# A change to a kernel

A Trainium2 kernel in Tile for eight cores. Each change is traced through the code before it is run; then its result is given, and at the end why.

## The inputs

From the reference program:

~~~python
kernel_name = 'mk_seq_postln_d1_jaxref_r4_906d6c'
~~~

The reference program's inputs, by name, type and shape, before any split over the cores:

~~~text
L0_attn_x: bfloat16 [8, 512, 256]
L0_attn_W_in: bfloat16 [256, 768]
L0_attn_b_in: bfloat16 [768]
L0_attn_short_w: bfloat16 [768, 3]
L0_attn_short_b: bfloat16 [768]
L0_attn_W1: bfloat16 [3, 64]
L0_attn_b1: bfloat16 [64]
L0_attn_f1: bfloat16 [64]
L0_attn_W2: bfloat16 [64, 64]
L0_attn_b2: bfloat16 [64]
L0_attn_f2: bfloat16 [64]
L0_attn_W3: bfloat16 [64, 256]
L0_attn_b3: bfloat16 [256]
L0_attn_filter_bias: bfloat16 [256]
L0_attn_W_out: bfloat16 [256, 256]
L0_attn_b_out: bfloat16 [256]
L0_ffn_gate_w: bfloat16 [16, 256]
L0_ffn_w1: bfloat16 [16, 128, 256]
L0_ffn_w3: bfloat16 [16, 128, 256]
L0_ffn_w2: bfloat16 [16, 256, 128]
L0_ffn_sw1: bfloat16 [128, 256]
L0_ffn_sw3: bfloat16 [128, 256]
L0_ffn_sw2: bfloat16 [256, 128]
~~~

## The kernel

This version passes the check below.

~~~python
import math
import ml_dtypes
import numpy as np
from concourse import mybir, bass
from concourse.libnrt import PhysicalAddress, get_dma_mask_from_physical, logical_to_physical_core_id
A = mybir.ActivationFunctionType
OP = mybir.AluOpType
F32, BF, F16, F32R = mybir.dt.float32, mybir.dt.bfloat16, mybir.dt.float16, mybir.dt.float32r
L, D, H = 512, 256, 128
RND = 12582912.0
TWO_PI = 6.283185
def input_shard_spec():
    s = ("core_a", "core_b", "hbm")
    return {
        "L0_attn_x": (s, None, None),
        "L0_ffn_w1": (s, None, None),
        "L0_ffn_w3": (s, None, None),
        "L0_ffn_w2": (s, None, None),
    }
def _consts():
    k = np.arange(256) + 0.5
    ang = 2 * np.pi * np.outer(np.arange(512), k) / 512
    f = np.concatenate([np.cos(ang), -np.sin(ang)], 1)
    part = lambda a: np.ascontiguousarray(a.reshape(-1, 128, a.shape[1]).transpose(1, 0, 2))
    fa = part(f[:256]).astype(np.float16)
    fb = part(-f[256:]).astype(np.float16)
    inv = part(f[:256].T).astype(np.float16)
    t = np.arange(L, dtype=np.float64) / (L - 1)
    i = np.arange(L, dtype=np.float64)
    ph = 1e-4 * 2 * np.pi * i / L
    pe = np.stack([t, np.cos(ph), -np.sin(ph), np.ones(L)])[:, ::-1] / (2 * np.pi)
    delta = np.abs(np.linspace(math.log(0.01) / 0.3, math.log(0.01) / 1.5, D))
    dec = np.exp(-t[:, None] * delta) * 2.0 ** (4 * (np.arange(L)[:, None] // 128))
    dec = part(dec).astype(np.float16)
    dout = part(np.exp(-delta[:, None] * (1 - t[None, :])) * 16.0).astype(np.float32)
    return dict(
        fa=fa, fb=fb, inv=inv, dec=dec, dout=dout,
        pe=np.ascontiguousarray(pe).astype(np.float32),
        i16=np.eye(128).astype(np.float16),
        ibf=np.eye(128).astype(ml_dtypes.bfloat16),
    )
def kernel(tc, ins, outs):
    nc = tc.nc
    V, S, G, T = nc.vector, nc.scalar, nc.gpsimd, nc.tensor
    I = {k.replace("L0_", ""): v for k, v in ins.items()}
    C = {k: nc.inline_tensor(v, name="c_" + k) for k, v in _consts().items()}
    with tc.tile_pool(name="sb", bufs=1) as sb, \
            tc.tile_pool(name="wk", bufs=3) as wk, \
            tc.tile_pool(name="dr", bufs=1, space=bass.MemoryType.DRAM) as dr, \
            tc.tile_pool(name="ps", bufs=1, space=bass.MemoryType.PSUM) as ps:
        def bank(dt=F32, tag="u", bufs=4):
            return ps.tile([128, 512 if dt in (F32, F32R) else 1024], dt, name="b_" + tag, tag=tag, bufs=bufs)
        fbank = lambda dt=F32: bank(dt, "f", 2)
        mbank = lambda dt=F32: bank(dt, "m", 2)
        mm = lambda out, l, r, st, sp: T.matmul(out, lhsT=l, rhs=r, start=st, stop=sp)
        p3 = lambda ap, n: ap.rearrange("p (a b) -> p a b", a=n)
        def load(eng, name, shape, src, dt=BF, dst=None):
            t_ = sb.tile(shape, dt, name=name)
            eng.dma_start(out=t_[:] if dst is None else dst(t_), in_=src)
            return t_
        def cload(eng, key, shape, dt):
            return load(eng, "k_" + key, shape, C[key][:], dt)
        junk = sb.tile([128, 512], BF, name="junk")
        V.memset(junk[:], 0.0)
        xn = load(nc.sync, "xn", [128, 4, 256], I["attn_x"][0].rearrange("(n p) d -> p n d", p=128))
        ibf = cload(nc.scalar, "ibf", [128, 128], BF)
        pe = sb.tile([128, 512], F32, name="pe")
        V.memset(pe[:], 0.0)
        w1f = sb.tile([128, 64], F32, name="w1f")
        V.memset(w1f[:], 0.0)
        f1b = load(nc.sync, "f1b", [4, 64], I["attn_f1"][:].unsqueeze(0).broadcast_to([4, 64]))
        w1a = load(nc.scalar, "w1a", [4, 64], I["attn_W1"][:], dst=lambda t_: t_[0:3, :])
        G.dma_start(out=w1a[3:4, :], in_=I["attn_b1"][:].unsqueeze(0))
        nc.sync.dma_start(out=pe[0:4, :], in_=C["pe"][:])
        wn = sb.tile([128, 2, 768], BF, name="wn")
        nc.scalar.dma_start(out=wn[:], in_=I["attn_W_in"][:].rearrange("(n p) w -> p n w", p=128))
        prm = sb.tile([6, 640], BF, name="prm")
        nc.sync.dma_start(out=prm[:, 0:384], in_=I["attn_short_w"][:].rearrange("(c p) k -> c (p k)", c=6))
        nc.scalar.dma_start(out=prm[:, 384:512], in_=I["attn_b_in"][:].rearrange("(c p) -> c p", c=6))
        G.dma_start(out=prm[:, 512:640], in_=I["attn_short_b"][:].rearrange("(c p) -> c p", c=6))
        w2a = load(nc.sync, "w2a", [65, 64], I["attn_W2"][:], dst=lambda t_: t_[0:64, :])
        G.dma_start(out=w2a[64:65, :], in_=I["attn_b2"][:].unsqueeze(0))
        sbz = sb.tile([128, 512], BF, name="sbz")
        V.memset(sbz[:], 0.0)
        G.dma_start(out=sbz[0:1, :], in_=I["attn_short_b"][256:768].unsqueeze(0))
        prm2 = sb.tile([2, 256], BF, name="prm2")
        G.dma_start(out=prm2[:, 0:128], in_=I["attn_filter_bias"][:].rearrange("(n p) -> n p", n=2))
        G.dma_start(out=prm2[:, 128:256], in_=I["attn_b_out"][:].rearrange("(n p) -> n p", n=2))
        warm = sb.tile([128, 2], F32, name="warm")
        V.memset(warm[:], 0.0)
        S.activation(warm[:, 1:2], warm[:, 0:1], A.Silu)
        f2b = load(nc.scalar, "f2b", [65, 64], I["attn_f2"][:].unsqueeze(0).broadcast_to([65, 64]))
        dec = cload(nc.sync, "dec", [128, 4, 256], F16)
        i16 = cload(nc.sync, "i16", [128, 128], F16)
        fa = cload(nc.scalar, "fa", [128, 2, 512], F16)
        e1 = load(nc.sync, "e1", [128, 2, 256], I["ffn_w1"][:].rearrange("e h d -> h e d"))
        e3 = load(nc.sync, "e3", [128, 2, 256], I["ffn_w3"][:].rearrange("e h d -> h e d"))
        e2 = load(nc.sync, "e2", [128, 2, 2, 128], I["ffn_w2"][:].rearrange("e (n p) h -> p e n h", p=128))
        w3a = load(G, "w3a", [65, 256], I["attn_W3"][:], F16, dst=lambda t_: t_[0:64, :])
        G.dma_start(out=w3a[64:65, :], in_=I["attn_b3"][:].unsqueeze(0))
        inv = cload(nc.sync, "inv", [128, 4, 256], F16)
        wo_b = load(nc.sync, "wo_b", [128, 2, 256], I["attn_W_out"][:].rearrange("(n p) w -> p n w", p=128))
        dout = cload(nc.sync, "dout", [128, 2, 512], F32)
        fb = cload(nc.sync, "fb", [128, 2, 512], F16)
        gw = load(nc.sync, "gw", [16, 256], I["ffn_gate_w"][:])
        s1 = load(nc.sync, "s1", [128, 256], I["ffn_sw1"][:])
        s3 = load(nc.sync, "s3", [128, 256], I["ffn_sw3"][:])
        s2 = load(nc.sync, "s2", [128, 2, 128], I["ffn_sw2"][:].rearrange("(n p) h -> p n h", p=128))
        ones = sb.tile([128, 128], BF, name="ones")
        V.memset(ones[:], 1.0)
        negh = sb.tile([128, 2], F32, name="negh")
        V.memset(negh[:], -0.5)
        epst = sb.tile([128, 1], F32, name="epst")
        V.memset(epst[:], 1e-5)
        rnd = sb.tile([128, 1], F32, name="rnd")
        V.memset(rnd[:], RND)
        xT = sb.tile([128, 2, 512], F16, name="xT")
        h1a = sb.tile([65, 512], F32, name="h1a")
        V.memset(h1a[64:65, :], 1.0)
        uT = sb.tile([128, 6, 514], F16, name="uT")
        V.memset(uT[:, :, 0:2], 0.0)
        xTb = sb.tile([128, 2, 512], F16, name="xTb")
        h2 = sb.tile([128, 4, 65], F16, name="h2")
        V.memset(h2[:, :, 64:65], 1.0)
        land = sb.tile([128, 8, 4, 256], BF, name="land")
        V.memset(land[:, :, 0, :], 0.0)
        V.tensor_tensor(w1f[0:4, :], w1a[:], f1b[:], OP.mult)
        G.memset(land[:, :, 2, :], 0.0)
        G.memset(land[:, :, 3, :], 0.0)
        def xpose(kc, copy):
            b = mbank(BF)
            for n in range(4):
                T.transpose(b[:, n * 128:n * 128 + 128], xn[:, n, kc * 128:kc * 128 + 128], ibf[:])
            copy(xT[:, kc, :], b[:, 0:512])
        par = sb.tile([128, 34], F32, name="par")
        parh = sb.tile([128, 18], F16, name="parh")
        dg = sb.tile([128, 6, 3, 128], F16, name="dg")
        def params():
            b = mbank(BF)
            for j in range(5):
                src = prm[:, j:384:3] if j < 3 else prm[:, 128 * j:128 * j + 128]
                T.transpose(b[:, 6 * j:6 * j + 6], src, ibf[0:6, 0:6])
            V.tensor_copy(parh[:], b[:, 0:18])
            V.tensor_copy(par[:, 0:30], b[:, 0:30])
        def params2_mm():
            b = fbank(BF)
            for j in range(2):
                T.transpose(b[:, 2 * j:2 * j + 2], prm2[:, 128 * j:128 * j + 128], ibf[0:2, 0:2])
            return b
        P_ = lambda j, c: par[:, 6 * j + c:6 * j + c + 1]
        fbias = par[:, 30:32]
        def diag(c0, eng):
            w = parh[:].rearrange("p (k c) -> p c k", k=3)[:, c0:c0 + 2, :]
            for c in range(2):
                eng.tensor_tensor(dg[:, c0 + c], ibf[:].unsqueeze(1).broadcast_to([128, 3, 128]),
                                  w[:, c, :].unsqueeze(2).broadcast_to([128, 3, 128]), OP.mult)
        def in_mm(c):
            b = bank()
            for kc in range(2):
                mm(b[:], wn[:, kc, 128 * c:128 * c + 128], xT[:, kc, :], kc == 0, kc == 1)
            return b
        def in_ev(c, b, eng):
            if eng is S:
                S.activation(uT[:, c, 2:514], b[:], A.Identity, bias=P_(3, c))
            else:
                V.tensor_scalar(uT[:, c, 2:514], b[:], P_(3, c), None, OP.add)
        red = {}
        def turns_tmp(key, src, np_, w):
            red[key] = wk.tile([np_, w], F32, name="tmp", tag="tmp")
            S.activation(red[key][:], src, A.Identity, bias=rnd[0:np_, :])
        def turns_sub(key, src, np_, w):
            n_ = sb.tile([np_, w], F32, name=key)
            V.scalar_tensor_tensor(n_[:], red[key][:], -RND, src, OP.add, OP.subtract)
            return n_
        w2f = sb.tile([65, 64], F32, name="w2f")
        K = [sb.tile([128, 1024], F16, name=f"K{i}") for i in range(2)]
        fh = [sb.tile([65, 512], F16, name=f"fh{i}") for i in range(2)]
        def keep_warm(b, n):
            for _ in range(n):
                mm(b[:], junk[:, 0:128], junk[:], True, True)
        def filt2_mm():
            b = fbank()
            for n in range(4):
                mm(b[:, 64 * n:64 * n + 64], h1a[:, 128 * n:128 * n + 128], w2f[:], True, True)
            return b
        def fh_mm(blk):
            b = fbank()
            if blk == 0:
                lst = [(0, fa, 0), (1, fa, 1)]
            else:
                lst = [(2, fa, 0), (3, fa, 1), (0, fb, 0), (1, fb, 1)]
            for j, (hc, f, c) in enumerate(lst):
                mm(b[0:65, :], h2[:, hc, :], f[:, c, :], j == 0, j == len(lst) - 1)
            return b
        def k_mm(blk, half):
            b = bank() if blk else fbank()
            for j in range(2):
                c = half * 2 + j
                mm(b[:, 256 * j:256 * j + 256], fh[blk][:, 128 * c:128 * c + 128], w3a[:], True, True)
            return b
        def k_evac(blk, half, b, eng):
            dst = K[blk][:, 512 * half:512 * half + 512]
            if eng is S:
                S.activation(dst, b[:], A.Copy, scale=2.0 ** -6)
            else:
                V.tensor_scalar(dst, b[:], 2.0 ** -6, None, OP.mult)
        vm = sb.tile([128, 4, 256], F16, name="vm")
        def conv_mm(n, part=None, b=None):
            if part != 1:
                b = bank()
                mm(b[:], ones[:], sbz[:], True, False)
            for c in (range(4) if part is None else (0, 1) if part == 0 else (2, 3)):
                for k in range(3):
                    mm(b[:, 128 * c:128 * c + 128], uT[:, 2 + c, 128 * n + k:128 * n + k + 128], dg[:, 2 + c, k, :], False, (c, k) == (3, 2))
            return b
        x1d = [sb.tile([128, 256], F16, name=f"x1d{n}") for n in range(4)]
        def conv_x1(n, b):
            V.tensor_tensor(x1d[n][:], b[:, 0:256], dec[:, n, :], OP.mult)
        def conv_vm(n, b):
            V.scalar_tensor_tensor(vm[:, n, :], b[:, 256:512], 2.0 ** (-4 - 4 * n), x1d[n][:], OP.mult, OP.mult)
        Vf = [sb.tile([128, 1024], F16, name=f"V{i}") for i in range(2)]
        def v_mm(blk, half):
            b = bank()
            for j in range(2):
                c = half * 2 + j
                for tcn in range(2):
                    mm(b[:, 256 * j:256 * j + 256], fa[:, tcn, 128 * c:128 * c + 128], vm[:, 2 * blk + tcn, :], tcn == 0, tcn == 1)
            return b
        def v_ev(blk, half, b):
            S.activation(Vf[blk][:, 512 * half:512 * half + 512], b[:], A.Copy, scale=0.25)
        x0 = sb.tile([128, 2, 512], F32R, name="x0")
        dx0 = sb.tile([128, 2, 512], F32, name="dx0")
        def x0_tap(c, k, eng):
            t_ = wk.tile([128, 512], F16, name=f"xt{k}")
            if eng is S:
                S.activation(t_[:], uT[:, c, k:k + 512], A.Identity, scale=P_(k, c))
                return t_
            eng.tensor_scalar(t_[:], uT[:, c, k:k + 512], P_(k, c), P_(4, c) if k == 2 else 0.0, OP.mult, OP.add)
            return t_
        def x0_add(ts, eng):
            eng.tensor_tensor(ts[0][:], ts[0][:], ts[1][:], OP.add)
        def x0_fin(c, blk, ts):
            tb = slice(256 * blk, 256 * blk + 256)
            G.tensor_tensor(x0[:, c, tb], ts[0][:, tb], ts[2][:, tb], OP.add)
        def x0_dec(c, blk):
            tb = slice(256 * blk, 256 * blk + 256)
            G.tensor_tensor(dx0[:, c, tb], x0[:, c, tb], dout[:, c, tb], OP.mult)
        def tr_mm(a1, a3, a2, b=None):
            b = mbank(BF) if b is None else b
            for n in range(2):
                T.transpose(b[:, 128 * n:128 * n + 128], a1(n), ibf[:])
                T.transpose(b[:, 256 + 128 * n:384 + 128 * n], a3(n), ibf[:])
                T.transpose(b[:, 512 + 128 * n:640 + 128 * n], a2(n), ibf[:])
            return b
        def tr_mm2(a1, a3, a2):
            b = tr_mm(a1, a3, a2, bank(BF))
            for kc in range(2):
                T.transpose(b[:, 768 + 16 * kc:784 + 16 * kc], gw[:, 128 * kc:128 * kc + 128], ibf[0:16, 0:16])
            return b
        mine = sb.tile([128, 2, 768], BF, name="mine")
        big = [sb.tile([128, 8, 768], BF, name=f"big{l}") for l in range(2)]
        shw = sb.tile([128, 768], BF, name="shw")
        gT = sb.tile([128, 2, 16], F16, name="gT")
        x2 = sb.tile([128, 4, 256], F16, name="x2")
        x2T = sb.tile([128, 2, 512], F16, name="x2T")
        cT = dr.tile([2, 16, 256], BF, name="cTd")
        cbc = sb.tile([128, 2, 16, 256], BF, name="cbc")
        m1 = sb.tile([128, 4, 1024], F16, name="m1")
        m0 = sb.tile([128, 2, 1024], F16, name="m0")
        P = [sb.tile([128, 1024], F16, name=f"P{i}") for i in range(3)]
        q4 = lambda ap: ap.rearrange("p (a b c) -> p a b c", a=2, b=2)
        def hsl(h):
            return slice(128 * h, 128 * h + 128)
        def mul_re(eng, dst, v, k, h):
            eng.tensor_tensor(p3(dst, 4)[:, :, hsl(h)], p3(v[:], 4)[:, :, hsl(h)], p3(k[:], 4)[:, :, hsl(h)], OP.mult)
        def mul_im(eng, dst, v, k, h):
            for r in range(2):
                eng.tensor_tensor(q4(dst)[:, r, :, hsl(h)], q4(v[:])[:, r, :, hsl(h)], q4(k[:])[:, 1 - r, :, hsl(h)], OP.mult)
        def cmul(eng, dst1, dst2, v, k):
            eng.tensor_tensor(dst1, v[:], k[:], OP.mult)
            eng.tensor_tensor(p3(dst2, 2), p3(v[:], 2), p3(k[:], 2)[:, ::-1, :], OP.mult)
        def csum(eng, dst, a, c, h=None):
            cut = (lambda t_, r: t_[:, 512 * r:512 * r + 512]) if h is None else (lambda t_, r: q4(t_)[:, r, :, hsl(h)])
            eng.tensor_tensor(cut(dst, 0), cut(a, 0), cut(a, 1), OP.subtract)
            eng.tensor_tensor(cut(dst, 1), cut(c, 0), cut(c, 1), OP.add)
        class LN:
            def __init__(self, src, dst):
                self.src, self.dst = src, dst
            def stats(self):
                st = wk.tile([128, 6], F32, name="st")
                V.bn_stats(st[:], self.src)
                self.mv = wk.tile([128, 2], F32, name="mv")
                V.bn_aggr(self.mv[:], st[:])
                self.rs = wk.tile([128, 1], F32, name="rs")
                ve = wk.tile([128, 1], F32, name="ve")
                V.tensor_scalar(ve[:], self.mv[:, 1:2], 1e-5, None, OP.add)
                G.tensor_tensor(self.rs[:], ve[:], negh[:, 0:1], OP.pow)
            def norm(self):
                V.tensor_scalar(self.dst, self.src, self.mv[:, 0:1], self.rs[:], OP.subtract, OP.mult)
            def norm_act(self):
                nm = wk.tile([128, 1], F32, name="nm")
                G.tensor_scalar(nm[:], self.mv[:, 0:1], -1.0, 0.0, OP.mult, OP.add)
                G.tensor_tensor(nm[:], nm[:], self.rs[:], OP.mult)
                S.activation(self.dst, self.src, A.Identity, bias=nm[:], scale=self.rs[:])
            def stats_act(self):
                st = wk.tile([128, 6], F32, name="st")
                V.bn_stats(st[:], self.src)
                self.mv = wk.tile([128, 2], F32, name="mv")
                V.bn_aggr(self.mv[:], st[:])
                self.rs = wk.tile([128, 1], F32, name="rs")
                sd = wk.tile([128, 1], F32, name="sd")
                S.activation(sd[:], self.mv[:, 1:2], A.Sqrt, bias=epst[:])
                V.reciprocal(self.rs[:], sd[:])
        y = [sb.tile([128, 2, 256], F32R, name=f"y{i}") for i in range(2)]
        def inv_mm(ps_, h):
            b = fbank()
            n = 4 * len(ps_)
            for i in range(n):
                c4 = i % 4
                mm(b[:, 0:256], ps_[i // 4][:, 256 * c4 + 128 * h:256 * c4 + 128 * h + 128], inv[:, c4, :], i == 0, i == n - 1)
            return b
        def y_ev(blk, h, b):
            V.tensor_tensor(y[blk][:, h, :], b[:, 0:256], dx0[:, h, 256 * blk:256 * blk + 256], OP.mult)
        def res_mm(n):
            b = mbank()
            for h in range(2):
                mm(b[:, 0:256], x0[:, h, 128 * n:128 * n + 128], wo2[:, h, :], h == 0, False)
            for kc in range(2):
                mm(b[:, 128 * kc:128 * kc + 128], xTb[:, kc, 128 * n:128 * n + 128], i16[:], False, False)
            return b
        def out_mm(n, h, b):
            blk, j = n // 2, n % 2
            mm(b[:, 0:256], y[blk][:, h, 128 * j:128 * j + 128], wo[:, h, :], False, h == 1)
        class LNPair:
            def __init__(self, srcs, dsts):
                self.srcs, self.dsts = srcs, dsts
                self.mv = wk.tile([128, 2, 2], F32, name="mvp")
                self.rs = wk.tile([128, 2], F32, name="rsp")
            def stats(self):
                st = [wk.tile([128, 6], F32, name=f"stp{j}") for j in range(2)]
                for j in range(2):
                    V.bn_stats(st[j][:], self.srcs[j])
                for j in range(2):
                    V.bn_aggr(self.mv[:, j, :], st[j][:])
                ve = wk.tile([128, 2], F32, name="vep")
                V.tensor_scalar(ve[:], self.mv[:, :, 1], 1e-5, None, OP.add)
                G.tensor_tensor(self.rs[:], ve[:], negh[:], OP.pow)
            def norm(self, j):
                V.tensor_scalar(self.dsts[j], self.srcs[j], self.mv[:, j, 0:1], self.rs[:, j:j + 1], OP.subtract, OP.mult)
        def x2t(n):
            bt = fbank(F16)
            for kc in range(2):
                T.transpose(bt[:, 128 * kc:128 * kc + 128], x2[:, n, 128 * kc:128 * kc + 128], i16[:])
            return bt
        def x2t_ev(n, bt):
            S.copy(x2T[:, :, 128 * n:128 * n + 128], p3(bt[:, 0:256], 2))
        bc = lambda ap: ap.broadcast_to([128, 2, 16])
        class Gate:
            def __init__(self, blk):
                self.blk = blk
            def logits(self):
                self.b = mbank()
                for j in range(2):
                    n = 2 * self.blk + j
                    for kc in range(2):
                        mm(self.b[:, 16 * j:16 * j + 16], x2T[:, kc, 128 * n:128 * n + 128], gT[:, kc, :], kc == 0, kc == 1)
            def top(self):
                l3 = p3(self.b[:, 0:32], 2)
                top = wk.tile([128, 2, 8], F32, name="top")
                for j in range(2):
                    V.max(top[:, j, :], self.b[:, 16 * j:16 * j + 16])
                self.th = wk.tile([128, 2, 16], F32, name="th")
                V.tensor_tensor(self.th[:], l3, bc(top[:, :, 0:1]), OP.subtract)
                S.activation(self.th[:], self.th[:], A.Tanh, scale=0.5)
                self.mk = wk.tile([128, 2, 16], F32, name="mk")
                V.tensor_tensor(self.mk[:], l3, bc(top[:, :, 3:4]), OP.is_ge)
            def weights(self):
                th, mk = self.th, self.mk
                den = wk.tile([128, 2, 16], F32, name="den")
                sm = wk.tile([128, 2, 1], F32, name="sm")
                self.cw = wk.tile([128, 2, 16], BF, name="cw")
                return [
                    lambda: (V.tensor_scalar(den[:], th[:], -1.0, 1.0, OP.mult, OP.add),
                             V.scalar_tensor_tensor(th[:], th[:], 1.0, mk[:], OP.add, OP.mult),
                             V.reciprocal(den[:], den[:])),
                    lambda: V.tensor_tensor(th[:], th[:], den[:], OP.mult),
                    lambda: V.tensor_reduce(sm[:], th[:], mybir.AxisListType.X, OP.add),
                    lambda: V.reciprocal(sm[:], sm[:]),
                    lambda: V.tensor_tensor(self.cw[:], th[:], bc(sm[:]), OP.mult),
                ]
            def spread(self):
                bt = mbank(BF)
                for j in range(2):
                    T.transpose(bt[0:16, 128 * j:128 * j + 128], self.cw[:, j, :], ibf[:])
                cs = wk.tile([16, 256], BF, name="cs")
                S.copy(cs[:], bt[0:16, 0:256])
                nc.sync.dma_start(out=cT[self.blk], in_=cs[:])
                for l in range(2):
                    es = slice(8 * l, 8 * l + 8)
                    nc.sync.dma_start(out=cbc[:, self.blk, es], in_=cT[self.blk, es].unsqueeze(0).broadcast_to([128, 8, 256]))
        act = sb.tile([128, 2, 17, 256], BF, name="act")
        def up(blk, u):
            ba, bb = bank(), bank()
            units = [shw[:]] if u == 0 else [big[(u - 1) // 4][:, 2 * ((u - 1) % 4) + i, :] for i in range(2)]
            lo = 16 if u == 0 else 2 * (u - 1)
            n = len(units)
            dst = act[:, blk, lo:lo + n, :]
            xs = slice(256 * blk, 256 * blk + 256)
            for (bk, off) in ((ba, 0), (bb, 256)):
                for i, w in enumerate(units):
                    for kc in range(2):
                        mm(bk[:, 256 * i:256 * i + 256], w[:, off + 128 * kc:off + 128 * kc + 128], x2T[:, kc, xs], kc == 0, kc == 1)
            sl = wk.tile([128, 512], BF, name="sl")
            S.activation(sl[:, 0:256 * n], ba[:, 0:256 * n], A.Silu)
            V.tensor_tensor(dst, p3(sl[:, 0:256 * n], n), p3(bb[:, 0:256 * n], n), OP.mult)
        def cmb(blk, u, eng):
            lo = 2 * (u - 1)
            dst = act[:, blk, lo:lo + 2, :]
            eng.tensor_tensor(dst, dst, cbc[:, blk, lo:lo + 2, :], OP.mult)
        fin = sb.tile([128, 4, 256], BF, name="fin")
        def down(n):
            blk, j = n // 2, n % 2
            b = fbank()
            r = b[:, 0:256]
            for kc in range(2):
                mm(b[:, 128 * kc:128 * kc + 128], x2T[:, kc, 128 * n:128 * n + 128], i16[:], kc == 0, False)
            for i in range(17):
                e = (16, *range(16))[i]
                w = shw[:, 512:768] if e == 16 else big[e // 8][:, e % 8, 512:768]
                mm(r, act[:, blk, e, 128 * j:128 * j + 128], w, False, i == 16)
            return LN(r, fin[:, n, :])
        pieces = ((0, 2), (2, 3), (3, 4))
        def send(cc, k):
            n0, n1 = pieces[k]
            r = cc.sems[k]
            for arm in tc.SwitchCoreId([mybir.EngineType.Pool], n=256):
                rank = arm.logical % 8
                phys = lambda q: logical_to_physical_core_id(arm.logical - rank + q, arm.node_id_4, trn_type="TRN2")
                pd = phys(0)
                if rank != 0:
                    pa = PhysicalAddress.from_phys(pd)
                    m = get_dma_mask_from_physical(arm.pa.phys % 128, pd % 128)
                    cc.remote_dma(land[:, rank, n0:n1], fin[:, n0:n1], remote_sem=r, pid=pa.pnc, routing_id=pa.rid, dma_engine_mask=m)
                else:
                    tot = sum(bin(get_dma_mask_from_physical(phys(q) % 128, pd % 128)).count("1") for q in range(1, 8))
                    if k == 0:
                        cc.wait_entry_barrier(synchronizes=[land[:]])
                    cc.wait_inc(r, tot, acquire=[land[:, :, n0:n1]])
        def store(k):
            o = outs[0][:].rearrange("b (n p) d -> p b n d", p=128)
            n0, n1 = pieces[k]
            nc.sync.dma_start(out=o[:, 0, n0:n1], in_=fin[:, n0:n1])
            for n in range(n0, n1):
                nc.sync.dma_start(out=o[:, 1:5, n], in_=land[:, 1:5, n])
                (nc.scalar if n == 3 else nc.sync).dma_start(out=o[:, 5:8, n], in_=land[:, 5:8, n])
        ET = mybir.EngineType
        order = tc.manual_schedule(engines={ET.PE, ET.Activation, ET.DVE, ET.Pool})
        order.__enter__()
        keep_warm(fbank(), 5)
        xpose(0, V.tensor_copy)
        xpose(1, V.tensor_copy)
        V.memset(land[:, :, 1, :], 0.0)
        b1 = fbank()
        mm(b1[0:64, :], w1f[:], pe[:], True, True)
        params()
        turns_tmp("n1", b1[0:64, :], 64, 512)
        bu = {2: in_mm(2)}
        n1 = turns_sub("n1", b1[0:64, :], 64, 512)
        in_ev(2, bu[2], S)
        for c in (3, 4, 5):
            bu[c] = in_mm(c)
        S.activation(h1a[0:64, :], n1[:], A.Sin, scale=-TWO_PI)
        V.scalar_tensor_tensor(w2f[:], w2a[:], 1.0 / (2 * math.pi), f2b[:], OP.mult, OP.mult)
        in_ev(3, bu[3], V)
        diag(2, V)
        in_ev(4, bu[4], S)
        in_ev(5, bu[5], S)
        diag(4, G)
        bu[0] = in_mm(0)
        wo = sb.tile([128, 2, 256], F32R, name="wo")
        wo2 = sb.tile([128, 2, 256], F32R, name="wo2")
        b2 = filt2_mm()
        turns_tmp("n2", b2[:, 0:256], 128, 256)
        cv = [conv_mm(0)]
        in_ev(0, bu[0], S)
        bp = params2_mm()
        n2 = turns_sub("n2", b2[:, 0:256], 128, 256)
        V.tensor_copy(par[:, 30:34], bp[:, 0:4])
        S.activation(h2[:, :, 0:64], p3(n2[:], 4), A.Sin, scale=-TWO_PI)
        ts0 = [x0_tap(0, 0, S), x0_tap(0, 1, S), x0_tap(0, 2, G)]
        for h in range(2):
            G.tensor_scalar(wo2[:, h, :], wo_b[:, h, :], fbias[:, h:h + 1], 0.0, OP.mult, OP.add)
        x0_add(ts0, G)
        cv.append(conv_mm(1))
        conv_x1(0, cv[0])
        conv_vm(0, cv[0])
        bf0 = fh_mm(0)
        bu[1] = in_mm(1)
        conv_x1(1, cv[1])
        conv_vm(1, cv[1])
        S.copy(fh[0][:], bf0[0:65, :])
        in_ev(1, bu[1], S)
        for kc in range(2):
            V.tensor_scalar(xTb[:, kc, :], xT[:, kc, :], par[:, 32 + kc:33 + kc], None, OP.add)
        bk = [k_mm(0, 0), k_mm(0, 1)]
        bv = [v_mm(0, 0), v_mm(0, 1)]
        k_evac(0, 1, bk[1], V)
        k_evac(0, 0, bk[0], S)
        v_ev(0, 0, bv[0])
        ts1 = [x0_tap(1, k, V) for k in range(3)]
        v_ev(0, 1, bv[1])
        V.tensor_tensor(ts1[0][:, 0:256], ts1[0][:, 0:256], ts1[1][:, 0:256], OP.add)
        bt = [tr_mm(*[(lambda n, t_=t_: t_[:, l, 128 * n:128 * n + 128]) for t_ in (e1, e3)], lambda n: e2[:, l, n, :]) for l in range(2)]
        S.copy(mine[:, 0, :], bt[0][:, 0:768])
        S.copy(mine[:, 1, :], bt[1][:, 0:768])
        x0_fin(0, 0, ts0)
        x0_dec(0, 0)
        x0_fin(1, 0, ts1)
        x0_dec(1, 0)
        gather = tc.collective(replica_groups=[list(range(8))], shared_outs=[big[0][:], big[1][:]], sems=2)
        cc = gather.__enter__()
        cast = lambda l: cc.remote_dma_broadcast_einops(big[l][:], mine[:, l, :], remote_sem=cc.sems[l], repeat="R p f -> S p R f")
        incs = [cast(0), cast(1)]
        mul_re(V, m0[:, 0, :], Vf[0], K[0], 0)
        mul_im(V, m0[:, 1, :], Vf[0], K[0], 0)
        mul_re(V, m0[:, 0, :], Vf[0], K[0], 1)
        csum(V, P[0], m0[:, 0, :], m0[:, 1, :], 0)
        mul_im(V, m0[:, 1, :], Vf[0], K[0], 1)
        csum(V, P[0], m0[:, 0, :], m0[:, 1, :], 1)
        bf1 = fh_mm(1)
        S.copy(fh[1][:], bf1[0:65, :])
        S.copy(wo[:], wo_b[:])
        ib = [inv_mm(P[0:1], 0)]
        cv = {2: conv_mm(2, 0)}
        ib.append(inv_mm(P[0:1], 1))
        y_ev(0, 0, ib[0])
        rb = [res_mm(0), res_mm(1)]
        y_ev(0, 1, ib[1])
        for h in range(2):
            for j in range(2):
                out_mm(j, h, rb[j])
        bk = [k_mm(1, 0), k_mm(1, 1)]
        k_evac(1, 0, bk[0], S)
        k_evac(1, 1, bk[1], S)
        ln = LNPair([rb[j][:, 0:256] for j in range(2)], [x2[:, j, :] for j in range(2)])
        ln.stats()
        conv_mm(2, 1, cv[2])
        bt = tr_mm2(lambda n: s1[:, 128 * n:128 * n + 128], lambda n: s3[:, 128 * n:128 * n + 128], lambda n: s2[:, n, :])
        S.copy(shw[:], bt[:, 0:768])
        for kc in range(2):
            S.copy(gT[:, kc, :].rearrange("p (l r) -> p l r", l=2), bt[:, 768 + 16 * kc:784 + 16 * kc].rearrange("p (r l) -> p l r", l=2))
        conv_x1(2, cv[2])
        conv_vm(2, cv[2])
        cv[3] = conv_mm(3)
        ln.norm(0)
        ln.norm(1)
        conv_x1(3, cv[3])
        conv_vm(3, cv[3])
        V.tensor_tensor(ts1[0][:, 256:512], ts1[0][:, 256:512], ts1[1][:, 256:512], OP.add)
        bx = [x2t(0), x2t(1)]
        x2t_ev(0, bx[0])
        x2t_ev(1, bx[1])
        G.tensor_tensor(m1[:, 0, :], Vf[0][:], K[1][:], OP.mult)
        cc.wait_inc(cc.sems[0], incs[0], acquire=[big[0][:]])
        G.tensor_tensor(p3(m1[:, 1, :], 2), p3(Vf[0][:], 2), p3(K[1][:], 2)[:, ::-1, :], OP.mult)
        csum(G, P[1], m1[:, 0, :], m1[:, 1, :])
        for c in range(2):
            x0_fin(c, 1, (ts0, ts1)[c])
            x0_dec(c, 1)
        cc.wait_inc(cc.sems[1], incs[1], acquire=[big[1][:]])
        gather.__exit__(None, None, None)
        ga = Gate(0)
        ga.logits()
        up(0, 0)
        ga.top()
        gw_ = ga.weights()
        bv = [v_mm(1, 0), v_mm(1, 1)]
        v_ev(1, 0, bv[0])
        v_ev(1, 1, bv[1])
        gw_[0]()
        up(0, 1)
        gw_[1]()
        V.tensor_tensor(m1[:, 2, 0:512], Vf[1][:, 0:512], K[0][:, 0:512], OP.mult)
        gw_[2]()
        V.tensor_tensor(m1[:, 2, 512:1024], Vf[1][:, 512:1024], K[0][:, 512:1024], OP.mult)
        gw_[3]()
        V.tensor_tensor(P[2][:, 0:512], m1[:, 2, 0:512], m1[:, 2, 512:1024], OP.subtract)
        gw_[4]()
        up(0, 2)
        V.tensor_tensor(p3(m1[:, 3, :], 2), p3(Vf[1][:], 2), p3(K[0][:], 2)[:, ::-1, :], OP.mult)
        up(0, 3)
        V.tensor_tensor(P[2][:, 0:512], P[2][:, 0:512], P[1][:, 0:512], OP.add)
        V.tensor_tensor(P[2][:, 512:1024], m1[:, 3, 0:512], m1[:, 3, 512:1024], OP.add)
        up(0, 4)
        V.tensor_tensor(P[2][:, 512:1024], P[2][:, 512:1024], P[1][:, 512:1024], OP.add)
        ga.spread()
        rb = [res_mm(2), res_mm(3)]
        ib = [inv_mm(P[2:3], 0), inv_mm(P[2:3], 1)]
        up(0, 5)
        y_ev(1, 0, ib[0])
        y_ev(1, 1, ib[1])
        for h in range(2):
            for j in range(2):
                out_mm(2 + j, h, rb[j])
        ln = LNPair([rb[j][:, 0:256] for j in range(2)], [x2[:, 2 + j, :] for j in range(2)])
        ln.stats()
        up(0, 6)
        ln.norm(0)
        ln.norm(1)
        up(0, 7)
        up(0, 8)
        bx = [x2t(2), x2t(3)]
        x2t_ev(2, bx[0])
        x2t_ev(3, bx[1])
        gb = Gate(1)
        gb.logits()
        gb.top()
        up(1, 0)
        gw_ = gb.weights()
        gw_[0]()
        for u in (2, 4, 6, 8):
            cmb(0, u, G)
        cmb(0, 1, V)
        gw_[1]()
        up(1, 1)
        gw_[2]()
        cmb(0, 3, V)
        gw_[3]()
        cmb(0, 5, V)
        gw_[4]()
        up(1, 2)
        cmb(0, 7, V)
        up(1, 3)
        gb.spread()
        l0 = down(0)
        up(1, 4)
        l0.stats()
        up(1, 5)
        l0.norm()
        l1 = down(1)
        for u in (2, 4):
            cmb(1, u, G)
        up(1, 6)
        l1.stats()
        cmb(1, 1, V)
        up(1, 7)
        l1.norm()
        cmb(1, 3, V)
        up(1, 8)
        for u in (5, 6, 7, 8):
            cmb(1, u, V)
        S.activation(warm[:, 1:2], warm[:, 0:1], A.Sqrt)
        l2 = down(2)
        l2.stats_act()
        l2.norm()
        l3 = down(3)
        l3.stats_act()
        l3.norm()
        order.__exit__(None, None, None)
        with tc.collective(replica_groups=[list(range(8))], shared_outs=[land[:]], sems=3, alternate_barrier_sems=True) as cc:
            for k in range(3):
                send(cc, k)
                store(k)
~~~

## The check

Each version is built for the chip and then run in the instruction-level simulator with its race detector on. The run must end, and the outputs must be finite and agree with the reference within bounds. A version can fail by a data race, a semaphore race, a deadlock, NaN or inf, wrong values, a read of memory that it has not written, or a refusal by the build. The simulator fills memory that was never written with NaN and refuses most reads of bytes that still belong to an earlier tile. Tile gives a tile its slot at its first write; tiles of one tag take their slots in the order in which the code first writes them, while other ready work may be reordered; a deadlock over slots is found when the kernel is built.

## Change 1, to the kernel above

~~~diff
--- before.py
+++ after.py
@@ -126,7 +126,6 @@
         V.memset(land[:, :, 0, :], 0.0)
         V.tensor_tensor(w1f[0:4, :], w1a[:], f1b[:], OP.mult)
         G.memset(land[:, :, 2, :], 0.0)
-        G.memset(land[:, :, 3, :], 0.0)
         def xpose(kc, copy):
             b = mbank(BF)
             for n in range(4):
@@ -429,7 +428,7 @@
                 w = shw[:, 512:768] if e == 16 else big[e // 8][:, e % 8, 512:768]
                 mm(r, act[:, blk, e, 128 * j:128 * j + 128], w, False, i == 16)
             return LN(r, fin[:, n, :])
-        pieces = ((0, 2), (2, 3), (3, 4))
+        pieces = ((0, 1), (1, 2), (2, 3), (3, 4))
         def send(cc, k):
             n0, n1 = pieces[k]
             r = cc.sems[k]
@@ -500,8 +499,15 @@
         conv_vm(1, cv[1])
         S.copy(fh[0][:], bf0[0:65, :])
         in_ev(1, bu[1], S)
+        trm = lambda l: tr_mm(*[(lambda n, t_=t_: t_[:, l, 128 * n:128 * n + 128]) for t_ in (e1, e3)], lambda n: e2[:, l, n, :])
+        bt = [trm(0)]
+        V.tensor_copy(mine[:, 0, :], bt[0][:, 0:768])
         for kc in range(2):
             V.tensor_scalar(xTb[:, kc, :], xT[:, kc, :], par[:, 32 + kc:33 + kc], None, OP.add)
+        gather = tc.collective(replica_groups=[list(range(8))], shared_outs=[big[0][:], big[1][:]], sems=2)
+        cc = gather.__enter__()
+        cast = lambda l: cc.remote_dma_broadcast_einops(big[l][:], mine[:, l, :], remote_sem=cc.sems[l], repeat="R p f -> S p R f")
+        incs = [cast(0)]
         bk = [k_mm(0, 0), k_mm(0, 1)]
         bv = [v_mm(0, 0), v_mm(0, 1)]
         k_evac(0, 1, bk[1], V)
@@ -509,66 +515,63 @@
         v_ev(0, 0, bv[0])
         ts1 = [x0_tap(1, k, V) for k in range(3)]
         v_ev(0, 1, bv[1])
-        V.tensor_tensor(ts1[0][:, 0:256], ts1[0][:, 0:256], ts1[1][:, 0:256], OP.add)
-        bt = [tr_mm(*[(lambda n, t_=t_: t_[:, l, 128 * n:128 * n + 128]) for t_ in (e1, e3)], lambda n: e2[:, l, n, :]) for l in range(2)]
-        S.copy(mine[:, 0, :], bt[0][:, 0:768])
+        V.tensor_tensor(ts1[0][:], ts1[0][:], ts1[1][:], OP.add)
+        bf1 = fh_mm(1)
+        bt.append(trm(1))
+        S.copy(fh[1][:], bf1[0:65, :])
         S.copy(mine[:, 1, :], bt[1][:, 0:768])
         x0_fin(0, 0, ts0)
         x0_dec(0, 0)
         x0_fin(1, 0, ts1)
         x0_dec(1, 0)
-        gather = tc.collective(replica_groups=[list(range(8))], shared_outs=[big[0][:], big[1][:]], sems=2)
-        cc = gather.__enter__()
-        cast = lambda l: cc.remote_dma_broadcast_einops(big[l][:], mine[:, l, :], remote_sem=cc.sems[l], repeat="R p f -> S p R f")
-        incs = [cast(0), cast(1)]
+        incs.append(cast(1))
+        for c in range(2):
+            x0_fin(c, 1, (ts0, ts1)[c])
+            x0_dec(c, 1)
         mul_re(V, m0[:, 0, :], Vf[0], K[0], 0)
         mul_im(V, m0[:, 1, :], Vf[0], K[0], 0)
         mul_re(V, m0[:, 0, :], Vf[0], K[0], 1)
         csum(V, P[0], m0[:, 0, :], m0[:, 1, :], 0)
         mul_im(V, m0[:, 1, :], Vf[0], K[0], 1)
         csum(V, P[0], m0[:, 0, :], m0[:, 1, :], 1)
-        bf1 = fh_mm(1)
-        S.copy(fh[1][:], bf1[0:65, :])
+        cv = {2: conv_mm(2, 0)}
+        ib = [inv_mm(P[0:1], 0)]
+        bk = [k_mm(1, 0), k_mm(1, 1)]
+        rb = [res_mm(0)]
+        ib.append(inv_mm(P[0:1], 1))
+        rb.append(res_mm(1))
+        k_evac(1, 0, bk[0], S)
+        k_evac(1, 1, bk[1], S)
         S.copy(wo[:], wo_b[:])
-        ib = [inv_mm(P[0:1], 0)]
-        cv = {2: conv_mm(2, 0)}
-        ib.append(inv_mm(P[0:1], 1))
         y_ev(0, 0, ib[0])
-        rb = [res_mm(0), res_mm(1)]
         y_ev(0, 1, ib[1])
+        V.tensor_tensor(m1[:, 0, :], Vf[0][:], K[1][:], OP.mult)
         for h in range(2):
             for j in range(2):
                 out_mm(j, h, rb[j])
-        bk = [k_mm(1, 0), k_mm(1, 1)]
-        k_evac(1, 0, bk[0], S)
-        k_evac(1, 1, bk[1], S)
         ln = LNPair([rb[j][:, 0:256] for j in range(2)], [x2[:, j, :] for j in range(2)])
         ln.stats()
         conv_mm(2, 1, cv[2])
+        cv[3] = conv_mm(3)
         bt = tr_mm2(lambda n: s1[:, 128 * n:128 * n + 128], lambda n: s3[:, 128 * n:128 * n + 128], lambda n: s2[:, n, :])
         S.copy(shw[:], bt[:, 0:768])
         for kc in range(2):
             S.copy(gT[:, kc, :].rearrange("p (l r) -> p l r", l=2), bt[:, 768 + 16 * kc:784 + 16 * kc].rearrange("p (r l) -> p l r", l=2))
         conv_x1(2, cv[2])
         conv_vm(2, cv[2])
-        cv[3] = conv_mm(3)
         ln.norm(0)
         ln.norm(1)
         conv_x1(3, cv[3])
         conv_vm(3, cv[3])
-        V.tensor_tensor(ts1[0][:, 256:512], ts1[0][:, 256:512], ts1[1][:, 256:512], OP.add)
         bx = [x2t(0), x2t(1)]
         x2t_ev(0, bx[0])
         x2t_ev(1, bx[1])
-        G.tensor_tensor(m1[:, 0, :], Vf[0][:], K[1][:], OP.mult)
         cc.wait_inc(cc.sems[0], incs[0], acquire=[big[0][:]])
         G.tensor_tensor(p3(m1[:, 1, :], 2), p3(Vf[0][:], 2), p3(K[1][:], 2)[:, ::-1, :], OP.mult)
         csum(G, P[1], m1[:, 0, :], m1[:, 1, :])
-        for c in range(2):
-            x0_fin(c, 1, (ts0, ts1)[c])
-            x0_dec(c, 1)
         cc.wait_inc(cc.sems[1], incs[1], acquire=[big[1][:]])
         gather.__exit__(None, None, None)
+        G.memset(land[:, :, 3, :], 0.0)
         ga = Gate(0)
         ga.logits()
         up(0, 0)
@@ -588,20 +591,20 @@
         gw_[4]()
         up(0, 2)
         V.tensor_tensor(p3(m1[:, 3, :], 2), p3(Vf[1][:], 2), p3(K[0][:], 2)[:, ::-1, :], OP.mult)
-        up(0, 3)
         V.tensor_tensor(P[2][:, 0:512], P[2][:, 0:512], P[1][:, 0:512], OP.add)
         V.tensor_tensor(P[2][:, 512:1024], m1[:, 3, 0:512], m1[:, 3, 512:1024], OP.add)
-        up(0, 4)
+        up(0, 3)
         V.tensor_tensor(P[2][:, 512:1024], P[2][:, 512:1024], P[1][:, 512:1024], OP.add)
         ga.spread()
         rb = [res_mm(2), res_mm(3)]
         ib = [inv_mm(P[2:3], 0), inv_mm(P[2:3], 1)]
-        up(0, 5)
+        up(0, 4)
         y_ev(1, 0, ib[0])
         y_ev(1, 1, ib[1])
         for h in range(2):
             for j in range(2):
                 out_mm(2 + j, h, rb[j])
+        up(0, 5)
         ln = LNPair([rb[j][:, 0:256] for j in range(2)], [x2[:, 2 + j, :] for j in range(2)])
         ln.stats()
         up(0, 6)
@@ -640,15 +643,17 @@
         l1 = down(1)
         for u in (2, 4):
             cmb(1, u, G)
+        cmb(1, 1, V)
+        cmb(1, 3, V)
         up(1, 6)
+        cmb(1, 6, G)
+        cmb(1, 5, V)
         l1.stats()
-        cmb(1, 1, V)
         up(1, 7)
+        cmb(1, 7, V)
+        up(1, 8)
+        cmb(1, 8, V)
         l1.norm()
-        cmb(1, 3, V)
-        up(1, 8)
-        for u in (5, 6, 7, 8):
-            cmb(1, u, V)
         S.activation(warm[:, 1:2], warm[:, 0:1], A.Sqrt)
         l2 = down(2)
         l2.stats_act()
@@ -657,7 +662,7 @@
         l3.stats_act()
         l3.norm()
         order.__exit__(None, None, None)
-        with tc.collective(replica_groups=[list(range(8))], shared_outs=[land[:]], sems=3, alternate_barrier_sems=True) as cc:
-            for k in range(3):
+        with tc.collective(replica_groups=[list(range(8))], shared_outs=[land[:]], sems=4, alternate_barrier_sems=True) as cc:
+            for k in range(4):
                 send(cc, k)
                 store(k)
~~~

### Trace

**Step 1. The hunks in diff order.**
- (a) `G.memset(land[:, :, 3, :], 0.0)` leaves the head.
- (b) `pieces` becomes `((0, 1), (1, 2), (2, 3), (3, 4))`.
- (c) `trm`, `bt = [trm(0)]` (tag "m") and `V.tensor_copy(mine[:, 0, :], ...)` are added after `in_ev(1, ...)`. The gather opens there, and `cast(0)` is issued.
- (d) The `ts1` add covers all 512 columns. `fh_mm(1)` (tag "f"), the copy to `fh[1]`, and block 1 of `x0_fin`/`x0_dec` move up; `trm(1)` ("m") now follows `fh_mm(1)`. `cast(1)` stays behind the first `x0_dec` pairs.
- (e) `conv_mm(2, 0)`, `inv_mm`, `k_mm(1, *)` and `res_mm` are reordered. `m1[:, 0, :]` moves from G to V.
- (f) `conv_mm(3)` goes before `tr_mm2` (tag "u"). Old copies of moved lines vanish. The land memset reappears after `gather.__exit__`.
- (g) `up(0, 3..5)` shift, and the `cmb(1, *)` calls are regrouped.
- (h) The last collective gets `sems=4` and `range(4)`.

**Step 2. Hunks (a) and (f): land slice 3.**
Is any byte of `land` read before it is written? Slices 0 and 1 are zeroed by V, slice 2 by G at the head, and slice 3 by G after the gather. The first reader is `store(3)`, `land[:, 1:5, 3]` and `land[:, 5:8, 3]`, after `order.__exit__`.
Remote writers target `land[:, rank, 3:4]` inside the last collective, which names `shared_outs=[land[:]]`. That collective is traced after the memset, and rank 0 carries `wait_entry_barrier(synchronizes=[land[:]])`. The builder's internals for that barrier are not printed. The memset is an access to the named tile before the context opens, so it falls under the named synchronisation.

**Step 3. Hunks (b) and (h): pieces.**
k=0 sends `fin[:, 0:1]` to `land[:, rank, 0:1]`, shape [128, 1, 256], on sems[0]. k=1 covers column 1, k=2 column 2, and k=3 column 3 on sems[3]. Four semaphores for indices 0 to 3 agree.
`tot` is counted over peers 1 to 7 and does not depend on piece width. Each k has its own semaphore, so no other piece's increments can satisfy its wait. `store(k)` reads only `n0:n1`, which `acquire=[land[:, :, n0:n1]]` covers on rank 0. The entry wait is still at k == 0, ahead of everything. On queue `n == 3` the index is still right. All four columns of `outs` are stored once.

**Step 4. Hunk (c): trm(0) and the early cast.**
Tag "m" by first write: xpose m1, m2; params m3; `trm(0)` m4; `trm(1)` m5. m4 takes the slot of m2, freed by the V copy into `xT`, long past.
The closure binds `t_` by default argument and `l` as a parameter, so `trm(0)` reads `e1[:, 0]`, `e3[:, 0]` and `e2[:, 0]`, all loaded at the head. Columns 0 to 767 of the bank are written by six transposes of 128, and V reads exactly 768. A bf16 PSUM read by V is legal by the Trainium skill's PSUM page, and the output is SBUF.
`cast(0)` reads `mine[:, 0]`, written by V on the line before. Pool reaches it after `x0_add(ts0, G)`, and V's copy does not wait on Pool work behind the cast. `incs[0]` exists before `cc.wait_inc(cc.sems[0], incs[0], ...)`, and `incs[1]` is appended before its wait. `big` has no earlier access.

**Step 5. Hunk (d): f banks.**
`k_mm(0, 0)` and `(0, 1)` are f6 and f7; `fh_mm(1)` is f8. f8 needs f6 or f7 free: `k_evac(0, 0, bk[0], S)`, earlier on S, or `k_evac(0, 1, bk[1], V)`, earlier on V, whose inputs come from earlier PE work.
PE then does `trm(1)`. S runs `k_evac(0,0)`, two `v_ev`, `fh[1]`, then `mine[:, 1]`. The `v_mm` they need precede on PE. Nothing loops back.
Is `ts1` complete for `x0_fin(1, 1)`? The V add now covers `[:]`, and tap 2 wrote all 512 columns. For c=0, `x0_add` was always full. Removing the later `256:512` add avoids adding twice.

**Step 6. Hunk (e): PE, S and V order.**
PE: `conv_mm(2,0)` u11, inv f9, `k_mm(1,0)` u12, `k_mm(1,1)` u13, res m6, inv f10, res m7. If slots go strictly in turn:
- u11 needs u7, read last by `conv_vm(1)`.
- u12 needs u8 (`in_ev(1)`); u13 needs u9 (`v_ev(0,0)`).
- f9 needs f7 (`k_evac(0,1)`); f10 needs f8 (the `fh[1]` copy).
- m6 needs m4 (the V copy); m7 needs m5 (the `mine[:, 1]` copy on S).

All these releases precede on their engines and depend on no PE work further on. inv reads `P[0]`, finished by V's second `csum` before any V wait on these banks.
V's new `m1[:, 0, :]` multiply needs both halves of `K[1]`. S writes them right after the `mine` copy, from u12 and u13, issued on PE before `res_mm(1)`. V stalls there briefly, while `out_mm` needs only y and `wo`. All three operands are full 128-partition f16 SBUF tiles. G reads `m1[:, 0, :]` later in `csum`, a tracked cross-engine dependency.
Does a pending accumulation suffer? `conv_mm(2, 0)` leaves its bank open until `conv_mm(2, 1)`. The Trainium skill says `first_mm` clears only its own bank, and every intervening start is in another live tile's bank.

**Step 7. Hunk (f): u slots around conv_mm(3).**
u14 is `conv_mm(3)`, taking u10's slot (`v_ev(0,1)`). u15 is `tr_mm2`, taking u12's slot, or u11's if slots go strictly in turn.
Could the u11 case lock? u11 is freed by `conv_vm(2)` on V, traced after `tr_mm2`. V reaches it after `ln.stats`, which needs `out_mm`, earlier on PE. `conv_x1(2)` needs `conv_mm(2, 1)`, also earlier on PE. Neither needs `tr_mm2` or the `shw` copy. No cycle in either case. `up(0, 0)` takes u16 and u17, freed by S and V work already behind it.

**Step 8. Hunk (g): up and cmb.**
PE now runs `up(0,3)`, spread, `res_mm(2)`, `res_mm(3)`, two inv, `up(0,4)`, four `out_mm`, `up(0,5)`. V runs the up-4 product, `y_ev` twice, the up-5 product, then stats. `out_mm` waits on `y_ev`, which waits on inv and the up-4 product, both earlier on PE. That closes.
`P[2]` gets its last V add before `inv_mm(P[2:3], ...)`. The add of `P[1]` waits on G's `csum`, which precedes the memset on Pool.
cmb for block 1: G takes 2, 4, 6; V takes 1, 3, 5, 7, 8. Each of 1 to 8 appears once, after its `up(1, u)`, and all come before `down(2)`. G's 6 sits ahead of the `pow` of l1; it needs the up-6 product, which V does before `l1.stats`. `l1.norm` frees its f bank before `down(3)` needs it.

**Step 9. Weighing.**
No uncovered read, lost increment or slot cycle was found. The riskiest new access is `cast(0)` reading `mine[:, 0]` inside a gather opened much earlier. `V.tensor_copy(mine[:, 0, :], bt[0][:, 0:768])` closes it, with Pool's wait on `incs[0]` unchanged. What remains is unseen builder behaviour for a fourth semaphore. The forecast is a pass.

Verdict before the run: it passes the check (chance of passing: 88 in 100).

### Result

The version passed the check.

## Why change 1 passed

A near version read memory that it had not written, or went out of bounds:

~~~text
concourse.bass_interp.WorkerFailure: Worker process crashed during simulation: 1 (exit code 1), 7 (exit code 1)
Worker 1 raised RuntimeError: Attempt to read data for sbuf tensor act_225 (id: 77) accessed memory that's uninitialized
(The other workers' errors are in this exception's `raised`, and on stderr.)
~~~

From that version to this one:

~~~diff
--- before.py
+++ after.py
@@ -642,9 +642,10 @@
         l0.norm()
         l1 = down(1)
-        for u in (2, 4, 6):
+        for u in (2, 4):
             cmb(1, u, G)
         cmb(1, 1, V)
         cmb(1, 3, V)
         up(1, 6)
+        cmb(1, 6, G)
         cmb(1, 5, V)
         l1.stats()
~~~

The place where the near version broke is the regrouped `cmb(1, u, ...)` calls. `cmb` multiplies `act[:, blk, lo:lo + 2, :]` in place, so it must be traced after the `up(1, u)` that first writes those slots. For u=6 the slots are `act[:, 1, 10:12, :]`. Block 0's `up` writes only `act[:, 0]`, so nothing else fills them.

Here `up(1, 6)` comes first and `cmb(1, 6, G)` directly after it. Pool's multiply therefore depends on V's product in `up`, and `down(2)` and `down(3)` read the weighted result. The other seven calls also follow their `up`.

The near version had `for u in (2, 4, 6): cmb(1, u, G)` ahead of `up(1, 6)`. Dependencies follow the order in which the code is traced, so no earlier write existed to wait for. The message names `act_225` as uninitialized. It names no instruction, but the only difference between the two versions is where Pool's u=6 multiply stands, and placed first it reads slots that nothing has written. The deciding rule comes from the code together with Tile's trace-order dependencies.

Had that read not been stopped, `up(1, 6)` would have overwritten the weighted slots with an unweighted product (not run). That the simulator accepts this version settles nothing about the chip.

The trace in hindsight. The forecast was right. Step 8 decided it: "Each of 1 to 8 appears once, after its `up(1, u)`" is the exact property the near version lacks, though Step 9 ranked `cast(0)` as riskier and did not single out `cmb(1, 6, G)`.

Step 9 is false in "with Pool's wait on `incs[0]` unchanged": `cc.wait_inc` executes nothing on Pool by default. It makes later accesses to `big[0]` on this core wait for the announced count. Step 4 is also inexact in "written by V on the line before": the `xTb` loop and the opening of the gather stand between `V.tensor_copy(mine[:, 0, :], ...)` and `cast(0)`, though the copy is still traced first. The verdict depends on neither.

Recounted, the bank numbers for tags "m", "f" and "u" hold. The pass settles, for the simulator, the open doubt about `sems=4`. Step 2 rested partly on the unprinted internals of `wait_entry_barrier`.

To carry over. When in-place updates are regrouped among the calls that first produce their slots, check for each index and block that the producer is traced before the update, since a reader traced first has no write to wait for.
